# A change to a kernel

A Trainium2 kernel in raw Bass. Each change is traced through the code before it is run; then its result is given, and at the end why.

## The inputs

From the reference program:

~~~python
kernel_name = 'mk_hybrid_d1_jaxref_r4_a2e620'
~~~

The reference program's inputs, by name, type and shape:

~~~text
L0_attn_a_x: float32 [32, 512, 256]
L0_attn_a_causal_mask: bool [1, 1, 512, 512]
L0_attn_a_W_qkv: float32 [256, 768]
L0_attn_a_W_out: float32 [256, 256]
L0_attn_b_Wq: float32 [256, 256]
L0_attn_b_Wk: float32 [64, 256]
L0_attn_b_Wv: float32 [64, 256]
L0_attn_b_Wo: float32 [256, 256]
L0_attn_b_q_gain: float32 [16]
L0_attn_b_pair_mix: float32 [8, 2, 2]
L0_ffn_W1: float32 [1024, 256]
L0_ffn_b1: float32 [1024]
L0_ffn_W2: float32 [256, 1024]
L0_ffn_b2: float32 [256]
~~~

## The kernel

This version passes the check below. Parts that the changes do not touch are left out, as marked.

~~~python
from contextlib import ExitStack
import numpy as np
import concourse.bass as bass
from concourse import mybir
ALU = mybir.AluOpType
ACT = mybir.ActivationFunctionType
X = mybir.AxisListType.X
F32 = mybir.dt.float32
F32R = mybir.dt.float32r
BF16 = mybir.dt.bfloat16
P = 128
NSEQ, S, D = 32, 512, 256
NT = S // P
KB = D // P
H, HD = 16, 16
HB = H // KB
HV = HD + 1
VW = 2 * HD
FF = 4 * D
FB = FF // P
KVH = 4
REP = H // KVH
W = 64
# ... lines 24 to 30 stand in the diff
ROOT_SCALE = 0.375
# ... lines 32 to 38 stand in the diff
    COL[_name] = (_at, _at + _w)
    _at += _w
NCONST = _at
def constants():
    c = np.zeros((P, NCONST), np.float32)
    def put(name, value):
        c[:, COL[name][0]:COL[name][1]] = np.asarray(value, np.float32).reshape(P, -1)
# ... lines 46 to 48 left out
    head = np.repeat(np.arange(HB), HV)[None, :]
    put("heads", p // HD == head)
    put("parity", (p // HD) % 2 == np.arange(2)[None, :])
# ... lines 52 to 58 stand in the diff
    table = lambda a, b: np.concatenate([a, b], 1).reshape(NT, P, HD).transpose(1, 0, 2)
    put("cos", table(cos, cos))
    put("sin", table(sin, -sin))
    return c
def needed(value):
    return not isinstance(value, int) or value > 0
def build(nc, x, w_qkv, w_out, w_b, wo_b, gain, mix, w1, b1, w2, b2, const, out):
    with ExitStack() as ctx:
        def sb(name, shape, dt=F32):
            return ctx.enter_context(nc.sbuf_tensor(name, shape, dt))
        def sem(name):
            return ctx.enter_context(nc.semaphore(name))
        cst = sb("cst", [P, NCONST])
        C = {n: cst[:, a:b] for n, (a, b) in COL.items()}
        ident, causal = C["ident"], C["causal"]
        ident_b = sb("ident_b", [P, P], BF16)
# ... lines 75 to 81 stand in the diff
        wob_h, wob_l = (sb(f"wob_{n}", [P, 2, D], F32R) for n in "hl")
        w1t = sb("w1t", [P, KB, FF], F32R)
        w2t = sb("w2t", [P, FB, D], F32R)
# ... lines 85 to 113 left out
        at, ff = Norm("at_"), Norm("ff_")
# ... lines 115 to 124 left out
        a_qz = sb("a_qz", [P, KB, 2, S])
# ... lines 126 to 133 left out
        b_step = sb("b_step", [P, NT, H + KVH])
        b_rs = sb("b_rs", [P, NT, H + KVH])
        b_sq = a_eq[:, :, 0:QK]
# ... lines 137 to 146 stand in the diff
        b_nT = a_relu[:, 1].rearrange("p (r n) -> p r n", r=REP)
        b_m = sb("b_m", [P, 2, 2 * 4], F32R)
        b_den = sb("b_den", [P, H])
        b_y, b_yh, b_yl = a_y, a_yh, a_yl
        Q = [ctx.enter_context(nc.psum_tensor(f"Q{n}", [P, S], F32)) for n in range(4)]
        HID = [ctx.enter_context(nc.psum_tensor(f"HID{n}", [P, S], F32)) for n in range(2)]
        Y = [ctx.enter_context(nc.psum_tensor(f"Y{n}", [P, S], F32)) for n in range(2)]
# ... lines 154 to 159 left out
        gain_in, loaded_first, loaded, setup, rounded, abs_sums, setup_pe, thr_set, quantised, prepared, ones_set = (sem(n) for n in (
            "gain_loaded", "qkv_weights_loaded", "weights_loaded", "setup_steps", "weights_rounded", "abs_row_sums", "abs_sum_ready", "thresholds_ready",
            "quantise_steps", "weights_prepared", "constants_set"))
        pool_gate, dve_gate = sem("pool_gate"), sem("dve_gate")
        x_in, stored = sem("x_loaded"), sem("x_stored")
        f_h, f_rr, f_act, f_lo, f_w2, f_out = (sem(n) for n in (
            "f_hidden_ready", "f_relu_ready", "f_hi_ready", "f_lo_ready", "f_down_done", "f_added"))
        (a_vp, a_v_s, a_kn, a_kt_s, a_qk, a_eq_s, a_rq_s, a_ph, a_qz_s, a_sc0, a_sc1, a_sc2, a_sc3, a_sm, a_u, a_st, a_o, a_ne, a_nt, a_dn,
         a_yn, a_t, a_h, a_l, a_p, a_out) = (sem("a_" + n) for n in (
             "v_projected", "v_ready", "k_turned", "k_ready", "qk_projected", "q_exp", "q_relu",
             "phi_ready", "q_split_by_parity", "scores_rows_0", "scores_rows_1", "scores_rows_2", "scores_rows_3", "scores_masked", "state_summed",
             "state_ready", "numerators", "numerators_evacuated", "numerators_turned",
# ... lines 172 to 191 stand in the diff
        block = ctx.enter_context(nc.Block())
        N_LOADS = 10
# ... lines 194 to 269 left out
        def _(pe):
# ... lines 271 to 284 left out
            def norm_half(n, turn, hf, bank):
                pe.wait_ge(n.normed, turn * NT + 2 * hf + 2)
                for k in range(KB):
                    for t in range(2):
                        mm = pe.transpose(bank[:, k * D + t * P:k * D + (t + 1) * P],
                                          n.xn[:, 2 * hf + t, k * P:(k + 1) * P], ident)
                mm.then_inc(n.turned, 1)
# ... lines 292 to 302 stand in the diff
                    pe.wait_ge(f_act, own * FB + 3)
                else:
                    pe.wait_ge(f_act, (carry + 1) * FB)
                norm_half(at, turn, hf, HID[0])
            def f_norm(turn):
# ... lines 308 to 313 stand in the diff
                if fb == 0:
                    pe.wait_ge(ff.lo, turn * 2 + 2)
                if fb == (UPS - 2 if banks is ONE_HID else UPS - 1) and at_turn is not None:
                    pe.wait_ge(at.lo, at_turn * 2 + 2)
# ... lines 318 to 389 left out
            def program(guarded):
                def phase1(s):
# ... lines 392 to 394 left out
                    def up(fb):
                        f_up(own if fb < UPS else carry, fb, turn_b, ONE_HID)
                    def down(fb):
                        f_down(own if fb < DOWNS else carry, fb)
                    def own_norm():
                        if own is not None:
                            f_norm(own)
                    def next_norm(half):
                        at_half(turn_b, half, own, carry)
# ... lines 404 to 481 left out
                    def turn_y(ch):
                        pe.wait_ge(a_yn, a * NT + ch + 1)
                        for k in range(KB):
                            mm = pe.transpose(Q[2][:, k * P:(k + 1) * P], a_y[:, k * P:(k + 1) * P], ident)
                        mm.then_inc(a_t, 1)
                    def project(ch):
                        pe.wait_ge(a_l, a * NT + ch + 1)
                        three(Q[2][:, 0:D], lambda k: (a_yh[:, k, :], a_yl[:, k, :]),
                              lambda k: (wout_h[:, k, :], wout_l[:, k, :]), KB).then_inc(a_p, 1)
# ... lines 491 to 552 left out
                    down(3)
                def phase2(s):
                    b, n, own, carry = s.b, second_turn(s.b), first_turn(s.a), second_turn(s.c)
# ... lines 556 to 671 stand in the diff
                                mm = pe.transpose(Q[2][:, (2 * i + rp) * P:(2 * i + rp + 1) * P],
                                                  b_nT[:, 2 * rp + i], ident)
                        mm.then_inc(b_nt, 1)
                    def turn_y(t):
                        pe.wait_ge(b_yn, b * NT + t + 1)
# ... lines 677 to 679 left out
                    def project(t):
                        pe.wait_ge(b_l2, b * NT + t + 1)
                        three(Q[2][:, 0:D], lambda k: (b_yh[:, k, :], b_yl[:, k, :]),
                              lambda k: (wob_h[:, k, :], wob_l[:, k, :]), 2).then_inc(b_pp, 1)
                    if b is None:
# ... lines 685 to 687 left out
                        qk(s.next_a, 1)
# ... lines 689 to 751 stand in the diff
                qk(0, 0)
# ... lines 753 to 757 left out
        def _(act):
# ... lines 759 to 767 left out
            def norm_hi(n, turn, banks, halves=range(2)):
                for hf in halves:
                    act.wait_ge(n.turned, turn * 2 + hf + 1)
                    act.activation(n.xh[:, :, hf * D:(hf + 1) * D],
                                   banks[hf][:, :].rearrange("p (k n) -> p k n", k=KB), ACT.Copy).then_inc(n.hi, 1)
            def f_norm(turn):
                if needed(turn * FB):
                    act.wait_ge(f_h, turn * FB)
                norm_hi(ff, turn, HID)
# ... lines 777 to 803 left out
            def raw(b, t):
# ... lines 805 to 807 left out
                if needed(b * NT + t - 1):
# ... lines 809 to 816 stand in the diff
                def phase1(s):
                    a, own, carry = s.a, second_turn(s.c), first_turn(s.b)
                    def relu(fb):
                        turn = own if fb < UPS else carry
                        if turn is not None:
                            f_relu(turn, fb, ONE_HID)
                    def own_norm():
                        if own is not None:
                            f_norm(own)
                    def next_norm(half):
                        if s.b is not None:
                            norm_for_b(s, AT_HID, (half,))
# ... lines 829 to 895 left out
                def phase2(s):
                    b, own, carry = s.b, first_turn(s.a), second_turn(s.c)
# ... lines 898 to 938 stand in the diff
                                       Q[3][:, :].rearrange("p (e r q) -> p r e q", e=2, r=REP), ACT.Copy).then_inc(b_ne, 1)
                    def y_hi(t):
                        act.wait_ge(b_t2, b * NT + t + 1)
                        if needed(b * NT + t):
                            act.wait_ge(b_pp, b * NT + t)
                        act.activation(b_yh[:], Q[2][:, 0:D].rearrange("p (k n) -> p k n", k=2), ACT.Copy).then_inc(b_h2, 1)
# ... lines 945 to 950 left out
                    if s.a is not None:
# ... lines 952 to 998 stand in the diff
                steps(act, phase1, phase2)
            both_ways(act, program)
        @block.vector
        def _(dve):
            dve.wait_ge(gain_in, 16)
            dve.tensor_reduce(wide_f[:, 0:1], gains[:, 0:H], X, ALU.max, apply_absolute_value=True).then_inc(setup, 1)
# ... lines 1005 to 1013 left out
            def prepare_rest():
# ... lines 1015 to 1038 left out
                dve.tensor_scalar(thr[:, 0:2], thr[:, 0:2], 0.5, None, ALU.mult).then_inc(thr_set, 1)
                dve.wait_ge(ones_set, 5)
# ... lines 1041 to 1047 stand in the diff
            def norm_stats(n, turn, src, tiles):
                if tiles[0] == 0 and needed(turn * NT):
# ... lines 1050 to 1079 left out
            def f_norm_lo(turn):
                if turn is not None:
                    norm_lo(ff, turn, HID)
# ... lines 1083 to 1093 left out
            def finish_second(s):
                if s.c is not None:
                    f_finish(second_turn(s.c), x3, x3)
# ... lines 1097 to 1121 left out
            def program(guarded):
# ... lines 1123 to 1125 left out
                    def low(fb):
                        f_lo_part(own if fb < UPS else carry, fb)
                    def own_apply():
                        f_apply(own, x3)
                    def own_norm_lo():
                        f_norm_lo(own)
                    def next_stats():
                        if s.b is not None:
                            stats_for_b(s)
                    def next_apply():
                        if s.b is not None:
                            norm_apply(at, turn_b, x2)
                    def next_norm_lo(half):
                        if s.b is not None:
                            norm_lo(at, turn_b, AT_HID, (half,))
# ... lines 1141 to 1150 left out
                            dve.tensor_scalar(a_qz[:, m, e, :], a_qT[:, m, :], C["parity"][:, e:e + 1], None,
                                              ALU.mult).then_inc(a_qz_s, 1)
# ... lines 1153 to 1181 left out
                    def y_lo(ch):
                        dve.wait_ge(a_h, a * NT + ch + 1)
                        dve.tensor_tensor(a_yl[:], Q[2][:, 0:D].rearrange("p (k n) -> p k n", k=KB), a_yh[:],
                                          ALU.subtract).then_inc(a_l, 1)
# ... lines 1186 to 1248 left out
                def phase2(s):
                    b, own, carry = s.b, first_turn(s.a), second_turn(s.c)
                    turn_a = first_turn(s.next_a)
                    def low(fb):
# ... lines 1253 to 1260 stand in the diff
                    def next_apply():
                        if s.next_a is not None:
                            norm_apply(at, turn_a, x0)
                    def next_norm_lo(half):
                        if s.next_a is not None:
                            norm_lo(at, turn_a, AT_HID, (half,))
# ... lines 1267 to 1314 left out
                    def norm_qk(t):
# ... lines 1316 to 1318 left out
                        if needed(j - 1):
                            dve.wait_ge(b_lo, j - 1)
                        dve.tensor_tensor(b_qr[:, t % 2], b_qn[:, t % 2],
# ... lines 1322 to 1341 stand in the diff
                        dve.reciprocal(b_den[:], o[:, :, HD]).then_inc(b_dn, 1)
                        dve.wait_ge(b_dn, b * NT + t + 1)
                        if needed(b * NT + t):
                            dve.wait_ge(b_t2, b * NT + t)
                        dve.tensor_tensor(b_y[:].rearrange("p (h j) -> p h j", j=HD), o[:, :, 0:HD],
                                          b_den[:].unsqueeze(2).broadcast_to([P, H, HD]), ALU.mult).then_inc(b_yn, 1)
                    def y_lo(t):
                        dve.wait_ge(b_h2, b * NT + t + 1)
                        dve.tensor_tensor(b_yl[:], Q[2][:, 0:D].rearrange("p (k n) -> p k n", k=2), b_yh[:],
                                          ALU.subtract).then_inc(b_l2, 1)
# ... lines 1352 to 1371 left out
                    sums(3)
# ... lines 1373 to 1430 stand in the diff
                    residual(3)
# ... lines 1432 to 1441 left out
        def _(pool):
# ... lines 1443 to 1462 left out
            def root(tmp, chain, start, dst, ready):
# ... lines 1464 to 1474 left out
                last = pool.tensor_tensor(dst, y, u, ALU.mult)
# ... lines 1476 to 1483 left out
            def program(guarded):
# ... lines 1485 to 1520 left out
                quantise()
# ... lines 1522 to 1535 stand in the diff
        "w2": W2.T,
# ... lines 1537 to 1553 left out
~~~

## The check

Each version is built for the chip and then run in the instruction-level simulator with its race detector on. The run must end, and the outputs must be finite and agree with the reference within bounds. A version can fail by a data race, a semaphore race, a deadlock, NaN or inf, wrong values, a read of memory that it has not written, or a refusal by the build. The simulator fills memory that was never written with NaN and refuses most reads of bytes that still belong to an earlier tile.

## Change 1, to the kernel above

~~~diff
--- before.py
+++ after.py
@@ -24,7 +24,6 @@
 NBL = S // W
 QK = (H + KVH) * HD
 NB = QK + KVH * HD
-SLOT = 4 * HD
 LN_EPS, A_EPS, RMS_EPS, Q_EPS = 1e-5, 1e-6, 1e-6, 1e-5
 MASKED = -1e30
 BR = 32
@@ -32,7 +31,7 @@
 UPS, DOWNS = 5, 4
 ROOT_GUESS = 0x5F3759DF
 SAFE_SCORE = 40.0
-_WIDTHS = dict(ident=P, causal=P, heads=HB * HV, parity=2, qodd=P, qfirst=P,
+_WIDTHS = dict(ident=P, causal=P, heads=HB * HV, parity=2, qodd=P, qodd_rows=2 * P, qfirst_rows=2 * P, hot=2 * W,
                cos=NT * HD, sin=NT * HD)
 COL, _at = {}, 0
 for _name, _w in _WIDTHS.items():
@@ -52,7 +51,10 @@
     k, qq = np.arange(P)[:, None], np.arange(W)[None, :]
     odd = np.where(k < W, qq < k, k - W <= qq)
     put("qodd", np.where(np.tile(odd.T, (2, 1)), 0.0, MASKED))
-    put("qfirst", np.where(np.tile(((k < W) & (k <= qq)).T, (2, 1)), 0.0, MASKED))
+    row = (np.arange(P) % BR)[:, None] + BR * np.arange(2)[None, :]
+    put("qodd_rows", np.where(odd.T, 0.0, MASKED)[row])
+    put("qfirst_rows", np.where(((k < W) & (k <= qq)).T, 0.0, MASKED)[row])
+    put("hot", row[:, :, None] == np.arange(W))
     inv = (1.0 / np.float32(10000.0) ** (np.arange(0, HD, 2, dtype=np.float32) / HD)).astype(np.float32)
     ang = np.outer(np.arange(S, dtype=np.float32), inv)
     cos, sin = np.cos(ang).astype(np.float32), np.sin(ang).astype(np.float32)
@@ -75,7 +77,9 @@
         neg_ident = sb("neg_ident", [P, P], F32R)
         ident_r = sb("ident_r", [P, P], F32R)
         qmask = sb("qmask", [P, P], BF16)
-        qfirst = sb("qfirst", [P, P], BF16)
+        qodd_rows = sb("qodd_rows", [P, 2, P], BF16)
+        qfirst_rows = sb("qfirst_rows", [P, 2, P], BF16)
+        hot = sb("hot", [P, 2, W], BF16)
         wqkv_h, wqkv_l = (sb(f"wqkv_{n}", [P, KB, 3 * D], F32R) for n in "hl")
         wout_h, wout_l = (sb(f"wout_{n}", [P, KB, D], F32R) for n in "hl")
         wb_h, wb_l = (sb(f"wb_{n}", [P, KB, NB], F32R) for n in "hl")
@@ -137,10 +141,10 @@
         b_qn, b_rsn, b_qr = (a_s[:, 0].rearrange("p a n -> p (a n)")[:, n * 2 * QK:(n + 1) * 2 * QK].rearrange(
             "p (u h d) -> p u h d", u=2, h=H + KVH) for n in range(3))
         b_raw = a_s[:, 1].rearrange("p a n -> p (a n)")[:, 0:NT * QK].rearrange("p (t n) -> p t n", t=NT)
-        b_p = a_qz
-        b_qs = sb("b_qs", [P, 2, H, 4, HD], F32R)
-        b_ks = sb("b_ks", [P, 2, KVH, 4, HD], F32R)
-        b_qT = sb("b_qT", [P, 2, NBL, REP * W], F32R)
+        b_p = a_qz[:].rearrange("p k e n -> p (k e) n")
+        b_qs = sb("b_qs", [P, 2, H, 2, HD], F32R)
+        b_ks = sb("b_ks", [P, 2, 2, KVH, 2, HD], F32R)
+        b_qT = sb("b_qT", [P, NBL, REP * W], F32R)
         b_kT = sb("b_kT", [P, 2, S], F32R)
         b_v = sb("b_v", [P, NT, KVH, VW])
         b_vm = sb("b_vm", [P, NT, KVH, VW])
@@ -172,20 +176,18 @@
              "denominator_steps", "normalised", "y_transposed", "y_hi", "y_lo", "projected", "added"))
         a_sc = (a_sc0, a_sc1, a_sc2, a_sc3)
         (b_qkv, b_raw_s, b_sq_s, b_v_s, b_ss_s, b_ch, b_rs_s, b_vm_s, b_rot, b_ro, b_rc_s, b_qr_s, b_hi, b_lo, b_t, b_te, b_mm,
-         b_mx, b_s0, b_s1, b_ex, b_o, b_ne, b_nt, b_dn, b_yn, b_t2, b_h2, b_l2, b_pp, b_out) = (sem("b_" + n) for n in (
+         b_mx, b_s0, b_s1, b_s2, b_s3, b_ex, b_o, b_ne, b_nt, b_dn, b_yn, b_t2, b_h2, b_l2, b_pp, b_out) = (sem("b_" + n) for n in (
              "projected", "raw_ready", "squares", "v_ready", "sums_of_squares", "rstd_steps", "rstd_ready", "straddling_v_ready",
              "rotated", "sine_products", "cosine_products", "qk_normed", "stack_hi", "stack_lo", "qk_transposed", "qk_evacuated",
-             "scores_for_max", "max_ready", "scores_even_groups", "scores_odd_groups", "exp_ready", "numerators",
+             "scores_for_max", "max_ready", "scores_group_0", "scores_group_1", "scores_group_2", "scores_group_3", "exp_ready", "numerators",
              "numerators_evacuated", "numerators_turned", "denominators", "normalised",
              "y_transposed", "y_hi", "y_lo", "out_projected", "added"))
-        b_s = (b_s0, b_s1)
+        b_s = (b_s0, b_s1, b_s2, b_s3)
         AT_HID = (HID[0], HID[0])
-        A_SCORES = (Q[3], Q[0], Q[1], HID[1])
+        A_SCORES = B_SCORES = (Q[3], Q[0], Q[1], HID[1])
         ONE_HID, TWO_HID = (HID[0], HID[0]), (HID[0], HID[1])
         def turn_bank(t, j):
-            if t < 2:
-                return (Q[2], Q[3], Q[2])[j]
-            return HID[(t, t + 1, t)[j] % 2]
+            return Q[3] if j and t == 0 else Q[2]
         QK_ORDER = (2, 3, 0, 1)
         def table(name, t, lo, hi):
             return C[name].rearrange("p (t d) -> p t d", t=NT)[:, t, lo:hi].unsqueeze(1).broadcast_to([P, H + KVH, hi - lo])
@@ -292,11 +294,9 @@
             def norm_transpose(n, turn, banks):
                 for hf in range(2):
                     norm_half(n, turn, hf, banks[hf])
-            def at_half(turn, hf, own, carry, b=None):
+            def at_half(turn, hf, own, carry):
                 if turn is None:
                     return
-                if hf == 0 and b is not None:
-                    pe.wait_ge(b_te, b * 12 + 11)
                 if hf:
                     pe.wait_ge(at.lo, turn * 2 + 1)
                 elif own is not None:
@@ -308,6 +308,14 @@
                 if needed(turn * FB):
                     pe.wait_ge(f_act, turn * FB)
                 norm_transpose(ff, turn, HID)
+            def f_half(turn, hf):
+                if turn is None:
+                    return
+                if hf:
+                    pe.wait_ge(ff.lo, turn * 2 + 1)
+                elif needed(turn * FB):
+                    pe.wait_ge(f_act, turn * FB)
+                norm_half(ff, turn, hf, HID[0])
             def f_up(turn, fb, at_turn=None, banks=TWO_HID):
                 if turn is None:
                     return
@@ -556,116 +564,113 @@
                     a_done = NSEQ if s.a is None else s.a + 1
                     turn_a = first_turn(s.next_a)
                     def up(fb):
-                        if fb in (2, 3) and own is not None:
-                            pe.wait_ge(b_te, b * 12 + 3 * fb + 3)
-                        if fb == UPS and carry is not None:
-                            pe.wait_ge(a_sm, a_done * 16)
-                        f_up(own if fb < UPS else carry, fb, turn_a)
+                        f_up(own if fb < UPS else carry, fb, turn_a, ONE_HID)
                     def down(fb):
                         f_down(own if fb < DOWNS else carry, fb)
-                    def own_norm():
-                        if own is not None:
-                            f_norm(own)
+                    def own_norm(half):
+                        f_half(own, half)
                     def next_norm(half):
-                        at_half(turn_a, half, own, carry, b)
-                    def turn_qk(t, j):
-                        if j == 0:
-                            pe.wait_ge(b_lo, b * NT + t + 1)
-                        if j == 2:
-                            pe.wait_ge(b_te, b * 12 + 3 * t + 1)
-                        elif t == 0:
-                            if j == 0:
-                                pe.wait_ge(a_out, a_done * NT)
+                        at_half(turn_a, half, own, carry)
+                    def turn_q(t):
+                        pe.wait_ge(b_lo, b * NT + t + 1)
+                        if t == 0:
+                            pe.wait_ge(a_out, a_done * NT)
                         elif t == 1:
-                            pe.wait_ge(b_te, b * 12 + 3 - j)
-                        elif own is not None:
-                            pe.wait_ge(f_act, own * FB + t - 1 + j)
+                            pe.wait_ge(b_te, b * 8 + 1)
                         else:
-                            pe.wait_ge(f_act, (carry + 1) * FB)
-                        if t == 3 and j == 0:
-                            pe.wait_ge(b_te, b * 12 + 9)
-                        src = b_ks[:, t % 2] if j == 2 else b_qs[:, t % 2, 8 * j:8 * j + 8]
-                        src = src.rearrange("p h s d -> p (h s d)")
-                        for r in range(2 if j == 2 else REP):
-                            mm = pe.transpose(turn_bank(t, j)[:, r * P:(r + 1) * P].bitcast(F32R),
-                                              src[:, r * P:(r + 1) * P], ident_r[:])
+                            pe.wait_ge(b_out, b * NT + t - 1)
+                        for r in range(REP):
+                            mm = pe.transpose(turn_bank(t, 0)[:, r * P:(r + 1) * P].bitcast(F32R),
+                                              b_qs[:, t % 2, KVH * r:KVH * (r + 1)].rearrange("p h s d -> p (h s d)"), ident_r[:])
                         mm.then_inc(b_t, 1)
-                    def keys(bl, g2, gp, nk):
+                    def turn_k(t):
+                        if t:
+                            pe.wait_ge(b_te, b * 8 + 2 * t + 1)
+                        for m in range(2):
+                            mm = pe.transpose(turn_bank(t, 1)[:, m * P:(m + 1) * P].bitcast(F32R),
+                                              b_ks[:, t % 2, m].rearrange("p h s d -> p (h s d)"), ident_r[:])
+                        mm.then_inc(b_t, 1)
+                    def rows_of(g):
+                        return slice(BR * g, BR * g + BR)
+                    def keys(bl, g, m, nk):
                         at_key = max(bl - 1, 0) * W
-                        return b_kT[64 * g2:64 * g2 + 64, gp, at_key:at_key + nk]
-                    def for_max(bl, g2, nk):
-                        dst = Q[g2][:, 0:4 * nk].rearrange("p (u k) -> p u k", u=4)
-                        pe.matmul(dst, ident_b[:], qmask[:, P - nk:P].unsqueeze(1).broadcast_to([P, 4, nk]),
+                        return b_kT[rows_of(g), m, at_key:at_key + nk]
+                    def for_max(bl, g, nk):
+                        at_col = bl % 2 * REP * W
+                        dst = B_SCORES[g][:, at_col:at_col + 2 * nk].rearrange("p (u k) -> p u k", u=2)
+                        pe.matmul(dst, ident_b[:], qmask[:, P - nk:P].unsqueeze(1).broadcast_to([P, 2, nk]),
                                   start=True, stop=False, skip_group_check=True)
-                        for gp in range(2):
-                            for rp in range(2):
-                                mm = pe.matmul(dst[:, 2 * gp + rp, :],
-                                               b_qT[64 * g2:64 * g2 + 64, gp, bl, rp * P:(rp + 1) * P],
-                                               keys(bl, g2, gp, nk), start=False, stop=True, skip_group_check=True)
+                        for rp in range(2):
+                            for m in range(2):
+                                mm = pe.matmul(dst[:, rp, :], b_qT[rows_of(g), bl, rp * P:(rp + 1) * P],
+                                               keys(bl, g, m, nk), start=False, stop=True, skip_group_check=True)
                         mm.then_inc(b_mm, 1)
-                    def mask(bl, g2):
-                        rows = slice(W * g2, W * g2 + W)
-                        pe.matmul(Q[g2][:, :].rearrange("p (u q) -> p u q", u=8), (qmask if bl else qfirst)[rows, :],
-                                  ident_b[rows, rows].unsqueeze(1).broadcast_to([W, 8, W]),
-                                  start=True, stop=False, skip_group_check=True)
-                    def score(bl, g2, gp):
-                        return pe.matmul(Q[g2][:, gp * REP * W:(gp + 1) * REP * W], keys(bl, g2, gp, P),
-                                         b_qT[64 * g2:64 * g2 + 64, gp, bl, :],
+                    def mask(bl, g, m, blocks=1):
+                        n, at_col = blocks * REP, bl % 2 * REP * W
+                        table = qodd_rows if bl else qfirst_rows
+                        pe.matmul(B_SCORES[g][:, at_col:at_col + n * W].rearrange("p (u q) -> p u q", u=n),
+                                  table[rows_of(g), m, :], hot[rows_of(g), m, :].unsqueeze(1).broadcast_to([BR, n, W]),
+                                  start=(m == 0 and (guarded or bl % 2 == 0)), stop=False, skip_group_check=True)
+                    def score(bl, g, m):
+                        at_col = bl % 2 * REP * W
+                        return pe.matmul(B_SCORES[g][:, at_col:at_col + REP * W], keys(bl, g, m, P), b_qT[rows_of(g), bl, :],
                                          start=False, stop=not guarded, skip_group_check=True)
-                    def scores(bl):
-                        j = b * NBL + bl
-                        if bl % 2 == 0:
-                            pe.wait_ge(b_te, b * 12 + 3 * (bl // 2) + 3)
-                        if bl == 0:
+                    def scores(t):
+                        pe.wait_ge(b_te, b * 8 + 2 * t + 2)
+                        if t == 0:
                             pe.wait_ge(b_v_s, (b + 1) * NT)
-                        if not guarded:
-                            if bl:
-                                pe.wait_ge(b_ex, j * 2 - 1)
-                            mask(bl, 0)
-                            if bl:
-                                pe.wait_ge(b_ex, j * 2)
-                            mask(bl, 1)
-                            for gp in range(2):
-                                for g2 in range(2):
-                                    mm = score(bl, g2, gp)
-                                    if gp:
-                                        mm.then_inc(b_s[g2], 1)
+                        else:
+                            pe.wait_ge(b_ne, b * NT + t)
+                            pe.wait_ge(b_ex, (b * NT + t) * KVH)
+                        if guarded:
+                            for bl in (2 * t, 2 * t + 1):
+                                for g in range(KVH):
+                                    for_max(bl, g, W if bl == 0 else P)
+                                    pe.wait_ge(b_mx, (b * NBL + bl) * KVH + g + 1)
+                                    for m in range(2):
+                                        mask(bl, g, m)
+                                    for m in range(2):
+                                        score(bl, g, m)
+                                    for rp in range(2):
+                                        mm = pe.matmul(B_SCORES[g][:, bl % 2 * REP * W + rp * P:bl % 2 * REP * W + (rp + 1) * P],
+                                                       b_m[:, bl % 2, 2 * g + rp:2 * g + rp + 1].broadcast_to([P, P]),
+                                                       neg_ident[:], start=False, stop=True, skip_group_check=True)
+                                    if bl % 2:
+                                        mm.then_inc(b_s[g], 1)
                             return
-                        for g2 in range(2):
-                            if bl:
-                                pe.wait_ge(b_ex, j * 2 - 1 + g2)
-                            for_max(bl, g2, W if bl == 0 else P)
-                            pe.wait_ge(b_mx, j * 2 + g2 + 1)
-                            mask(bl, g2)
-                            for gp in range(2):
-                                score(bl, g2, gp)
-                            for u in range(4):
-                                mm = pe.matmul(Q[g2][:, u * P:(u + 1) * P],
-                                               b_m[:, bl % 2, 4 * g2 + u:4 * g2 + u + 1].broadcast_to([P, P]),
-                                               neg_ident[:], start=False, stop=True, skip_group_check=True)
-                            mm.then_inc(b_s[g2], 1)
-                    def numer(bl):
-                        t, e = divmod(bl, 2)
-                        if e == 0:
+                        for m in range(2):
                             if t:
-                                pe.wait_ge(b_ne, b * NT + t)
+                                for g in range(KVH):
+                                    mask(2 * t, g, m, 2)
                             else:
-                                pe.wait_ge(b_v_s, (b + 1) * NT)
-                                pe.wait_ge(b_te, b * 12 + 5)
-                            if t == 1:
-                                pe.wait_ge(b_vm_s, (b + 1) * 32)
-                        pe.wait_ge(b_ex, (b * NBL + bl + 1) * 2)
-                        v = b_v[:, t] if e or t == 0 else b_vm[:, t]
-                        for g in range(KVH):
-                            gp, g2 = divmod(g, 2)
-                            pe.matmul(Q[3][VW * g:VW * (g + 1), e * REP * W:(e + 1) * REP * W], v[:, g, :],
-                                      b_p[:, e, g2, gp * REP * W:(gp + 1) * REP * W],
-                                      start=(e == 0), stop=True, skip_group_check=True).then_inc(b_o, 1)
+                                for bl in range(2):
+                                    for g in range(KVH):
+                                        mask(bl, g, m)
+                        for bl in (2 * t, 2 * t + 1):
+                            for m in range(2):
+                                for g in range(KVH):
+                                    mm = score(bl, g, m)
+                                    if bl % 2 and m:
+                                        mm.then_inc(b_s[g], 1)
+                    def numer(t):
+                        pe.wait_ge(b_ex, (b * NT + t + 1) * KVH)
+                        if t == 0:
+                            pe.wait_ge(b_v_s, (b + 1) * NT)
+                        if t == 1:
+                            pe.wait_ge(b_vm_s, (b + 1) * 32)
+                        for e in range(2):
+                            v = b_v[:, t] if e or t == 0 else b_vm[:, t]
+                            for g in range(KVH):
+                                mm = pe.matmul(Q[3][VW * g:VW * (g + 1), e * REP * W:(e + 1) * REP * W], v[:, g, :],
+                                               b_p[:, g, e * REP * W:(e + 1) * REP * W],
+                                               start=(e == 0), stop=True, skip_group_check=True)
+                                if e:
+                                    mm.then_inc(b_o, 1)
                     def turn_numer(t):
                         pe.wait_ge(b_ne, b * NT + t + 1)
-                        if t == 0:
-                            pe.wait_ge(b_te, b * 12 + 6)
-                        if t:
+                        if t < NT - 1:
+                            pe.wait_ge(b_te, b * 8 + 2 * t + 4)
+                        else:
                             pe.wait_ge(b_out, b * NT + t)
                         for i in range(2):
                             for rp in range(2):
@@ -689,63 +694,52 @@
                         return
                     up(5)
                     down(4)
+                    turn_q(0)
+                    turn_k(0)
+                    down(5)
                     up(6)
+                    scores(0)
+                    turn_q(1)
+                    down(6)
                     up(7)
-                    turn_qk(0, 0)
-                    turn_qk(0, 1)
-                    down(5)
-                    turn_qk(0, 2)
-                    scores(0)
-                    down(6)
+                    turn_k(1)
+                    numer(0)
+                    down(7)
+                    own_norm(0)
                     scores(1)
-                    own_norm()
-                    turn_qk(1, 0)
-                    turn_qk(1, 1)
-                    down(7)
-                    turn_qk(1, 2)
-                    numer(0)
+                    turn_numer(0)
+                    own_norm(1)
+                    turn_y(0)
+                    up(0)
+                    project(0)
                     numer(1)
-                    up(0)
+                    turn_q(2)
+                    down(0)
+                    turn_k(2)
+                    up(1)
                     scores(2)
-                    turn_numer(0)
-                    up(1)
-                    turn_qk(2, 0)
-                    turn_y(0)
-                    scores(3)
-                    down(0)
-                    turn_qk(2, 1)
-                    turn_qk(2, 2)
-                    project(0)
-                    numer(2)
-                    numer(3)
-                    up(2)
-                    turn_qk(3, 0)
-                    scores(4)
                     turn_numer(1)
                     down(1)
-                    turn_qk(3, 1)
                     turn_y(1)
-                    scores(5)
-                    numer(4)
+                    up(2)
                     project(1)
-                    turn_qk(3, 2)
-                    numer(5)
-                    scores(6)
+                    numer(2)
+                    turn_q(3)
                     next_norm(0)
+                    turn_k(3)
+                    down(2)
+                    scores(3)
                     turn_numer(2)
+                    next_norm(1)
+                    turn_y(2)
+                    project(2)
+                    numer(3)
                     up(3)
-                    numer(6)
-                    turn_y(2)
-                    scores(7)
-                    down(2)
-                    project(2)
-                    next_norm(1)
-                    numer(7)
-                    down(3)
                     turn_numer(3)
-                    up(4)
                     qk(s.next_a, 0, b)
                     turn_y(3)
+                    down(3)
+                    up(4)
                     qk(s.next_a, 1, b)
                     project(3)
                 norm_transpose(at, 0, Q)
@@ -809,8 +803,8 @@
                     act.wait_ge(b_ss_s, b * NT + t - 1)
                 act.activation(b_sq[:, t % 2], Q[t % 2][:, 0:QK], ACT.Square).then_inc(b_sq_s, 1)
                 act.activation(b_raw[:, t], Q[t % 2][:, 0:QK], ACT.Copy).then_inc(b_raw_s, 1)
-                if t == 0 and needed(b * NBL):
-                    act.wait_ge(b_o, b * NBL * KVH)
+                if t == 0 and needed(b * NT):
+                    act.wait_ge(b_o, b * NT * KVH)
                 act.activation(b_v[:, t, :, 0:HD], Q[t % 2][:, QK:NB].rearrange("p (h j) -> p h j", h=KVH),
                                ACT.Copy).then_inc(b_v_s, 1)
             def program(guarded):
@@ -898,41 +892,42 @@
                     def relu(fb):
                         turn = own if fb < UPS else carry
                         if turn is not None:
-                            f_relu(turn, fb)
-                    def own_norm():
+                            f_relu(turn, fb, ONE_HID)
+                    def own_norm(half):
                         if own is not None:
-                            f_norm(own)
+                            if half == 0 and needed(own * FB):
+                                act.wait_ge(f_h, own * FB)
+                            norm_hi(ff, own, AT_HID, (half,))
                     def next_norm(half):
                         if s.next_a is not None:
                             norm_for_a(s, AT_HID, (half,))
                     def stack_hi(t):
                         act.wait_ge(b_qr_s, b * NT + t + 1)
-                        if needed(b * 12 + 3 * t - 3):
-                            act.wait_ge(b_t, b * 12 + 3 * t - 3)
-                        act.activation(b_qs[:, t % 2, :, 0:2, :], b_qr[:, t % 2, 0:H, :].unsqueeze(2).broadcast_to([P, H, 2, HD]),
+                        if needed(b * NT + t - 1):
+                            act.wait_ge(b_t, b * 8 + 2 * t - 2)
+                        act.activation(b_qs[:, t % 2, :, 0, :], b_qr[:, t % 2, 0:H, :], ACT.Copy).then_inc(b_hi, 1)
+                        act.activation(b_ks[:, t % 2, 0], b_qr[:, t % 2, H:, :].unsqueeze(2).broadcast_to([P, KVH, 2, HD]),
                                        ACT.Copy).then_inc(b_hi, 1)
-                        act.activation(b_ks[:, t % 2, :, 0::2, :], b_qr[:, t % 2, H:, :].unsqueeze(2).broadcast_to([P, KVH, 2, HD]),
-                                       ACT.Copy).then_inc(b_hi, 1)
-                    def evacuate(t, j):
-                        if t == 0 and j == 0 and needed(b * NBL):
-                            act.wait_ge(b_s0, b * NBL)
-                            act.wait_ge(b_s1, b * NBL)
-                        act.wait_ge(b_t, b * 12 + 3 * t + j + 1)
-                        if j < 2:
-                            act.activation(b_qT[:, j, 2 * t:2 * t + 2, :].rearrange("p e (r q) -> p r e q", r=REP),
-                                           turn_bank(t, j)[:, :].rearrange("p (r e q) -> p r e q", r=REP, e=2), ACT.Copy).then_inc(b_te, 1)
-                        else:
-                            act.activation(b_kT[:, :, t * P:(t + 1) * P],
-                                           turn_bank(t, j)[:, 0:2 * P].rearrange("p (r n) -> p r n", r=2), ACT.Copy).then_inc(b_te, 1)
-                    def exps(bl):
-                        j = b * NBL + bl
-                        if needed(j - 1):
-                            act.wait_ge(b_o, (j - 1) * KVH)
-                        for g2 in range(2):
-                            act.wait_ge(b_s[g2], j + 1)
-                            act.activation(b_p[:, bl % 2, g2, :], Q[g2][:, :], ACT.Exp).then_inc(b_ex, 1)
+                    def evacuate_q(t):
+                        if t == 0 and needed(b * NT):
+                            for group in b_s:
+                                act.wait_ge(group, b * NT)
+                        act.wait_ge(b_t, b * 8 + 2 * t + 1)
+                        act.activation(b_qT[:, 2 * t:2 * t + 2, :].rearrange("p e (r q) -> p r e q", r=REP),
+                                       turn_bank(t, 0)[:, :].rearrange("p (r e q) -> p r e q", r=REP, e=2), ACT.Copy).then_inc(b_te, 1)
+                    def evacuate_k(t):
+                        act.wait_ge(b_t, b * 8 + 2 * t + 2)
+                        act.activation(b_kT[:, :, t * P:(t + 1) * P],
+                                       turn_bank(t, 1)[:, 0:2 * P].rearrange("p (m n) -> p m n", m=2), ACT.Copy).then_inc(b_te, 1)
+                    def exps(t):
+                        j = b * NT + t
+                        if needed(j):
+                            act.wait_ge(b_o, j * KVH)
+                        for g in range(KVH):
+                            act.wait_ge(b_s[g], j + 1)
+                            act.activation(b_p[:, g, :], B_SCORES[g][:, :], ACT.Exp).then_inc(b_ex, 1)
                     def evacuate_numer(t):
-                        act.wait_ge(b_o, (b * NBL + 2 * t + 2) * KVH)
+                        act.wait_ge(b_o, (b * NT + t + 1) * KVH)
                         if needed(b * NT + t):
                             act.wait_ge(b_nt, b * NT + t)
                         act.activation(b_nT.rearrange("p r (e q) -> p r e q", e=2),
@@ -952,47 +947,40 @@
                         raw(b, 3)
                     relu(5)
                     stack_hi(0)
+                    evacuate_q(0)
+                    evacuate_k(0)
                     relu(6)
-                    evacuate(0, 0)
-                    evacuate(0, 1)
-                    evacuate(0, 2)
+                    stack_hi(1)
+                    exps(0)
+                    evacuate_q(1)
                     relu(7)
-                    exps(0)
-                    stack_hi(1)
+                    evacuate_k(1)
+                    stack_hi(2)
+                    evacuate_numer(0)
+                    own_norm(0)
                     exps(1)
-                    own_norm()
-                    evacuate(1, 0)
-                    evacuate(1, 1)
-                    stack_hi(2)
-                    evacuate(1, 2)
-                    evacuate_numer(0)
+                    own_norm(1)
+                    y_hi(0)
                     relu(0)
+                    evacuate_numer(1)
+                    stack_hi(3)
+                    evacuate_q(2)
+                    evacuate_k(2)
+                    relu(1)
                     exps(2)
-                    relu(1)
-                    y_hi(0)
-                    evacuate(2, 0)
-                    stack_hi(3)
+                    y_hi(1)
+                    relu(2)
+                    evacuate_numer(2)
+                    evacuate_q(3)
+                    next_norm(0)
+                    evacuate_k(3)
                     exps(3)
-                    evacuate(2, 1)
-                    evacuate(2, 2)
-                    evacuate_numer(1)
-                    relu(2)
-                    evacuate(3, 0)
-                    exps(4)
-                    y_hi(1)
-                    evacuate(3, 1)
-                    exps(5)
-                    evacuate(3, 2)
-                    evacuate_numer(2)
-                    exps(6)
-                    next_norm(0)
+                    next_norm(1)
                     y_hi(2)
+                    evacuate_numer(3)
                     relu(3)
-                    exps(7)
-                    next_norm(1)
-                    evacuate_numer(3)
+                    y_hi(3)
                     relu(4)
-                    y_hi(3)
                 round_first()
                 norm_hi(at, 0, Q)
                 round_rest()
@@ -1041,7 +1029,9 @@
                 dve.tensor_copy(ident_b[:], ident).then_inc(prepared, 1)
                 dve.tensor_copy(ident_r[:], ident).then_inc(prepared, 1)
                 dve.tensor_scalar(neg_ident[:], ident, -1.0, None, ALU.mult).then_inc(prepared, 1)
-                dve.tensor_copy(qfirst[:], C["qfirst"]).then_inc(prepared, 1)
+                dve.tensor_copy(qfirst_rows[:], C["qfirst_rows"].rearrange("p (m k) -> p m k", m=2)).then_inc(prepared, 1)
+                dve.tensor_copy(qodd_rows[:], C["qodd_rows"].rearrange("p (m k) -> p m k", m=2)).then_inc(prepared, 1)
+                dve.tensor_copy(hot[:], C["hot"].rearrange("p (m q) -> p m q", m=2)).then_inc(prepared, 1)
                 dve.tensor_copy(qmask[:], C["qodd"]).then_inc(prepared, 1)
                 dve.tensor_scalar(share[:], ones_f[0:4 * BR, :], 1.0 / BR, None, ALU.mult).then_inc(prepared, 1)
                 dve.tensor_scalar(gains[:, 0:H], gains[:, 0:H], HD ** -0.5 * ROOT_SCALE, None, ALU.mult).then_inc(prepared, 1)
@@ -1253,8 +1243,9 @@
                         f_lo_part(own if fb < UPS else carry, fb)
                     def own_apply():
                         f_apply(own, x1)
-                    def own_norm_lo():
-                        f_norm_lo(own)
+                    def own_norm_lo(half):
+                        if own is not None:
+                            norm_lo(ff, own, AT_HID, (half,))
                     def next_stats():
                         if s.next_a is not None:
                             stats_for_a(s)
@@ -1322,20 +1313,20 @@
                                           b_rs[:, t, :].unsqueeze(2).broadcast_to([P, H + KVH, HD]), ALU.mult).then_inc(b_qr_s, 1)
                     def stack_lo(t):
                         dve.wait_ge(b_hi, (b * NT + t + 1) * 2)
-                        dve.tensor_tensor(b_qs[:, t % 2, :, 2:4, :], b_qr[:, t % 2, 0:H, :].unsqueeze(2).broadcast_to([P, H, 2, HD]),
-                                          b_qs[:, t % 2, :, 0:2, :], ALU.subtract)
-                        dve.tensor_tensor(b_ks[:, t % 2, :, 1::2, :], b_qr[:, t % 2, H:, :].unsqueeze(2).broadcast_to([P, KVH, 2, HD]),
-                                          b_ks[:, t % 2, :, 0::2, :], ALU.subtract).then_inc(b_lo, 1)
+                        dve.tensor_tensor(b_qs[:, t % 2, :, 1, :], b_qr[:, t % 2, 0:H, :], b_qs[:, t % 2, :, 0, :], ALU.subtract)
+                        dve.tensor_tensor(b_ks[:, t % 2, 1], b_qr[:, t % 2, H:, :].unsqueeze(2).broadcast_to([P, KVH, 2, HD]),
+                                          b_ks[:, t % 2, 0], ALU.subtract).then_inc(b_lo, 1)
                     def maxima(bl):
                         nk = W if bl == 0 else P
-                        j = b * NBL + bl
-                        if needed(j - 1):
-                            dve.wait_ge(b_s0, j - 1)
-                            dve.wait_ge(b_s1, j - 1)
-                        for g2 in range(2):
-                            dve.wait_ge(b_mm, j * 2 + g2 + 1)
-                            dve.tensor_reduce(b_m[:, bl % 2, 4 * g2:4 * g2 + 4],
-                                              Q[g2][:, 0:4 * nk].rearrange("p (u k) -> p u k", u=4), X, ALU.max).then_inc(b_mx, 1)
+                        at_col = bl % 2 * REP * W
+                        if needed(b * NT + bl // 2):
+                            for group in b_s:
+                                dve.wait_ge(group, b * NT + bl // 2)
+                        for g in range(KVH):
+                            dve.wait_ge(b_mm, (b * NBL + bl) * KVH + g + 1)
+                            dve.tensor_reduce(b_m[:, bl % 2, 2 * g:2 * g + 2],
+                                              B_SCORES[g][:, at_col:at_col + 2 * nk].rearrange("p (u k) -> p u k", u=2), X,
+                                              ALU.max).then_inc(b_mx, 1)
                     def normalise(t):
                         o = Q[2][:, :].rearrange("p (h j) -> p h j", j=VW)
                         dve.wait_ge(b_nt, b * NT + t + 1)
@@ -1373,58 +1364,55 @@
                     low(5)
                     stack_lo(0)
                     rotate(1)
+                    roots(1)
                     low(6)
-                    roots(1)
                     cosines(2)
                     norm_qk(1)
-                    own_apply()
                     if guarded:
                         maxima(0)
+                        maxima(1)
                     stack_lo(1)
+                    own_apply()
                     low(7)
                     rotate(2)
                     norm_qk(2)
-                    if guarded:
-                        maxima(1)
-                    own_norm_lo()
-                    finish_second(s)
                     stack_lo(2)
                     cosines(3)
+                    own_norm_lo(0)
                     if guarded:
                         maxima(2)
+                        maxima(3)
+                    finish_second(s)
                     normalise(0)
+                    own_norm_lo(1)
                     rotate(3)
+                    y_lo(0)
+                    norm_qk(3)
                     low(0)
-                    norm_qk(3)
-                    y_lo(0)
+                    residual(0)
                     stack_lo(3)
+                    next_stats()
                     low(1)
                     if guarded:
-                        maxima(3)
-                    residual(0)
-                    next_stats()
-                    if guarded:
                         maxima(4)
+                        maxima(5)
                     normalise(1)
                     y_lo(1)
-                    if guarded:
-                        maxima(5)
+                    next_apply()
                     residual(1)
-                    next_apply()
+                    low(2)
+                    next_norm_lo(0)
                     if guarded:
                         maxima(6)
+                        maxima(7)
                     normalise(2)
-                    low(2)
-                    next_norm_lo(0)
                     y_lo(2)
+                    next_norm_lo(1)
                     f2_stats(0)
-                    low(3)
-                    if guarded:
-                        maxima(7)
                     residual(2)
                     f2_stats(1)
-                    next_norm_lo(1)
                     normalise(3)
+                    low(3)
                     f2_stats(2)
                     y_lo(3)
                     low(4)
@@ -1522,14 +1510,14 @@
                 steps(pool, phase1, phase2)
             both_ways(pool, program)
 def arrays_of(x, W_qkv, W_out, Wq, Wk, Wv, Wo, q_gain, pair_mix, W1, b1, W2, b2):
-    wq = Wq.T.reshape(D, 2, 2, REP, HD).transpose(0, 1, 3, 2, 4).reshape(D, D)
+    wq = Wq.T.reshape(D, KVH, REP, HD).transpose(0, 2, 1, 3).reshape(D, D)
     return {
         "x": x,
         "w_qkv": W_qkv,
         "w_out": W_out.reshape(KB, 4, 2, HD, D).transpose(1, 0, 2, 3, 4).reshape(D, D),
         "w_b": np.concatenate([wq, Wk.T, Wv.T], 1),
         "wo_b": Wo.T.reshape(KVH, 2, 2, HD, D).transpose(2, 1, 0, 3, 4).reshape(2, P, D),
-        "gain": q_gain.reshape(2, 2, REP).transpose(0, 2, 1).reshape(H),
+        "gain": q_gain.reshape(KVH, REP).T.reshape(H),
         "mix": np.repeat(pair_mix.reshape(KVH, 2, 4).transpose(1, 0, 2).reshape(H // 2, 4), HD, axis=0),
         "w1": W1.T,
         "b1": b1.reshape(FB, P).T,
~~~

### Trace

1. Hunks in order.
- Constants: `SLOT` and `qfirst` go; `qodd_rows`, `qfirst_rows`, `hot` come (256, 256 and 128 columns).
- SBUF: bf16 `qodd_rows`, `qfirst_rows`, `hot`; `b_qs` [P,2,16,2,16], `b_ks` [P,2,2,4,2,16], `b_qT` [P,8,256], `b_p` a 4x512 view of `a_qz`.
- Semaphores: `b_s` has four members; `B_SCORES` = Q3, Q0, Q1, HID1; `turn_bank` gives Q3 only for the t=0 keys, else Q2.
- PE: `f_half` is new; `turn_q`, `turn_k`, `scores(t)`, `numer(t)` are rewritten and phase 2 reordered.
- ACT: `raw` waits `b*NT*KVH`; stack, evacuate, exps and order are rewritten.
- DVE: three table copies on `prepared`, half norms, `stack_lo`, `maxima`, order.
- Host: `wq` and `gain` permuted.

2. Does it fit? `b_qT` falls by 8 KiB and `b_qs` by 4 KiB. `cst` grows by 512*4 = 2 KiB and the bf16 tables by about 1 KiB. Net use falls.

3. Head layout. `wq` becomes (REP, KVH, HD), so head = 4r+g, and `gain` becomes (REP, KVH) too. `turn_q` takes heads 4r..4r+3, columns (g, s, d) = 4*2*16 = 128. After the transpose, partitions 32g..32g+31 hold q_hi and q_lo. `b_ks[:, slot, m]` repeats k_hi (m=0) or k_lo (m=1) twice, in the same rows. Two K=32 products give (q_hi+q_lo)(k_hi+k_lo). Bank g has columns e*256 + r*64 + q, which `numer` reads and `evacuate_numer` unpacks as `(e r q)`. The values agree.

4. Mask tables. `row = p%32 + 32m`; `hot[p,m,q]` is one where row==q, so the two m products sum to mask[q][k]. `odd.T` is [64,128], and indexing with [128,2] gives [128,2,128], which reshapes to 256. For t>=1, `mask(2t, g, m, 2)` spans 8*64 = 512 columns, one bank. For t=0, bl=0 uses the first table and bl=1 the odd one.

5. PSUM written bits. Unguarded t=0: bl=0, m=0 starts and clears the bank; bl=1, m=0 has `start=False` and overwrites clear bits at 256..511; m=1 then adds. Guarded: bl=1's `for_max` and mask clear bits again, but bl=0's columns are finished and their data stay, since the Trainium skill's PSUM page says `first_mm` clears bits, not data. `numer` starts each 32-partition quadrant at e=0 only. The sums are intact.

6. Row tiles. Could two row tiles write one bank together? Rows 32g go only to bank g, and g=0..3 are different banks. The guarded K=128 products share bank g with K=32 ones, but they occupy the same row group, so they are not independent row tiles.

7. `b_t` and `b_te`, 8 per sequence. `turn_q(0)` writes Q2 and `turn_k(0)` Q3. `turn_q(1)` waits `b*8+1`, `turn_k(1)` waits `b*8+3`, `turn_numer(0)` waits `b*8+4`. `turn_q(2)` waits `b_out` b*4+1 after `project(0)`; `turn_k(2)` waits +5; `turn_numer(1)` +6; `turn_numer(2)` +8; `turn_numer(3)` `b_out` +3. Every Q2 rewrite follows its reader. `stack_hi(2)` waits `b*8+2`, the end of turn 0 in that slot; for b>0, t=0 waits 8b-2, the previous turn 2. Correct.

8. Q3 carries group 0 and numerators. `scores(t)` waits `b_ne` b*4+t and `b_ex` (b*4+t)*4; `numer(t)` waits `b_ex` (b*4+t+1)*4. At t=0, `b_te` b*8+2 frees Q3 of the keys, and `b_v_s` frees Q0 and Q1. HID1 was last used in phase 1; `turn_q(0)` waits `a_out` earlier on PE. Phase 1's later HID1 writes follow `numer(3)`, which waited on all exps.

9. Reuse of `b_m`, `b_p`, `b_qT`. `maxima(2)` waits all four `b_s` at b*4+1, so both blocks of t=0 have read `b_m`. `exps(t)` waits `b_o` j*4, the last four numerators of t-1. `evacuate_q(0)` waits each `b_s` at b*4. `raw` now uses 16 per sequence for `b_o`, matching four per t.

10. HID0 alone for FF. `f_half(own,0)` waits `f_act` own*8, after carry's up(7); half 1 waits `ff.lo` 2*own+1; `up(0)` waits 2*own+2. `next_norm(0)` follows `up(2)` and waits `f_act` own*8+3. `up(3)` waits `at.lo` 2*turn+2 under `banks is ONE_HID` and stands after `next_norm(1)`.

11. Deadlock walk, first part. PE `scores(0)` guarded needs `maxima(0)`, which follows `low(6)` and `norm_qk(1)`; relu(6) precedes on ACT and up(6) on PE. `stack_hi(1)` needs `norm_qk(1)`, ahead of maxima. `down(7)` needs `low(7)`, after `relu(7)`, after `evacuate_q(1)`, whose `turn_q(1)` PE issued before up(7). `scores(1)` needs `evacuate_numer(0)`, before `exps(1)`; `maxima(2)` follows `own_norm_lo(0)`, whose PE half precedes `scores(1)`.

12. Middle. `turn_q(2)` needs `residual(0)`: DVE does `y_lo(0)`, `norm_qk(3)`, `low(0)`, and up(0) and project(0) are earlier on PE. `maxima(4)` needs `low(1)`; up(1) and relu(1) stand before scores(2) and exps(2). `turn_q(3)` needs `residual(1)`, after `next_apply`.

13. End. `scores(3)` needs `evacuate_k(3)`, after ACT `next_norm(0)`, already issued by PE. `up(3)` needs `next_norm_lo(1)`, after `y_lo(2)`, which needs `turn_y(2)`, earlier on PE. `turn_numer(3)` needs `residual(2)`, before `normalise(3)`. `low(3)`, then `y_lo(3)`: `y_hi(3)` follows relu(3), and turn_y(3) precedes up(4). No cycle in the printed order.

14. `prepared` rises by two more, and the printed hunk's last writes are `share` and `gains`. Is a fixed wait now two short? Its waits are in left-out lines. A stale count would leave `share` or the scaled `gains` uncovered unless a later DVE increment covers them. This stays open, as do unseen waits on `b_o` or `b_te`. Total `b_ex` per sequence stays 16, so an unseen wait in `qk` would keep its meaning.

15. Operands: the new bf16 tables are written by DVE before use, subject to step 14. ACT copies write SBUF F32R; every output fits one bank; start partitions are 0, 32, 64, 96. All legal.

16. Weighing: no printed line yields a fault. The riskiest new access is group 0's scores in Q3 beside the numerators, closed by `pe.wait_ge(b_ne, b * NT + t)` and `numer`'s `b_ex` wait. The residual doubt is an unseen fixed count on `prepared`, which would show as a data race. The forecast is a pass.

Verdict before the run: it passes the check (chance of passing: 72 in 100).

### Result

The version passed the check.

## Why change 1 passed

A near version failed with a data race:

~~~text
PsumBankConflict: PSUM bank conflict (core 0): Activation READ(HID1) and the earlier PE WRITE(HID1) both use PSUM bank 5, partitions 0-31, and nothing orders them: the earlier instruction is PE instruction #724 and engine Activation is only synchronized with PE instructions through #704.
Prior Instruction I-5659 :  PE Matmult out=[dt.float32@HID1_set+256:[[512, 128], [1, 256]]] in=[dt.float32r@b_qT_set+197888:[[2048, 32], [1, 256]], dt.float32r@b_kT_set+98560:[[1024, 32], [1, 128]]] start_tensor_calc=False stop_tensor_calc=True tile_size=(32, 128) tile_position=(96, 0) 
[cut]
~~~

From that version to this one:

~~~diff
--- before.py
+++ after.py
@@ -893,5 +893,5 @@
                         turn = own if fb < UPS else carry
                         if turn is not None:
-                            f_relu(turn, fb)
+                            f_relu(turn, fb, ONE_HID)
                     def own_norm(half):
                         if own is not None:
~~~

Phase 2 now gives HID1 to attention: `B_SCORES = (Q[3], Q[0], Q[1], HID[1])` makes it the bank of score group 3. In phase 2 the feed-forward path therefore leaves HID1 here on both sides. PE does so with `f_up(own if fb < UPS else carry, fb, turn_a, ONE_HID)`. The reader on ACT must follow, and `f_relu(turn, fb, ONE_HID)` makes it do so, because `ONE_HID` is `(HID[0], HID[0])`.

The near version differs only there, with `f_relu(turn, fb)`. Its body and default are left out. Likely it picks the second of two banks for odd `fb`, as `TWO_HID` does in `f_up`. ACT then reads HID1, while the hidden block sits in HID0.

The message shows that read against a PE product on `b_qT` and `b_kT` at `tile_position=(96, 0)`, writing HID1 from column 256. That is `score` for g = 3 and an odd block. ACT was synchronised with PE only through #704, and the write is #724. A wait on the up-projection orders ACT after that projection, not after a later score.

The rule comes from the message: two engines' accesses to one bank and partition range need an order. The Trainium skill's PSUM page says the same per bank and quadrant. That odd blocks would also get wrong values is not run.

On a chip. No chip run of this version is shown, and a pass in the simulator leaves that open.

The trace in hindsight. The forecast was right, but the trace did not examine the deciding pair. Step 10 says "HID0 alone for FF" and checks only PE waits and transposes. No step names ACT's `f_relu(turn, fb, ONE_HID)`. Step 16 ranks Q3 as riskiest; its waits hold, but the near version broke on HID1.

Step 6 is false in "they occupy the same row group": the K=128 products with `ident_b[:]` span all four 32-row groups, the K=32 scores one.

The pass settles step 14's doubt about a stale `prepared` count, as far as the check sees, and its doubt about unseen waits on `b_o` and `b_te`. Those rested on left-out lines.

To carry over. When a change hands one of two alternating PSUM banks to another use, check that the engine reading the old results was switched to the remaining bank together with the engine writing them, since its semaphore waits do not encode the bank.
